# A change to a kernel

A Trainium2 kernel in raw Bass. Each change is traced through the code before it is run; then its result is given, and at the end why.

## The inputs

The reference program's inputs, by name, type and shape:

~~~text
x: float32 [12500, 32]
src: int32 [200000]
dst: int32 [200000]
edge_attr3_2x32: float32 [200000, 2, 32]
L0_gnn_W_l_in: float32 [64, 32]
L0_gnn_b_l_in: float32 [64]
L0_gnn_W_r_in: float32 [64, 32]
L0_gnn_W_l_out: float32 [32, 64]
L0_gnn_b_l_out: float32 [32]
L0_gnn_W_r_out: float32 [32, 64]
L1_gnn_W1: float32 [32, 32]
L1_gnn_b1: float32 [32]
L1_gnn_W2s: float32 [32, 64]
L1_gnn_b2s: float32 [64]
L1_gnn_W2d: float32 [32, 64]
L1_gnn_b2d: float32 [64]
L1_gnn_attn: float32 [1, 2, 32]
~~~

## The kernel

This version passes the check below. Parts that the changes do not touch are left out, as marked.

~~~python
import concourse.bass as bass
from concourse import mybir
from concourse.alu_op_type import AluOpType as ALU
from contextlib import ExitStack
F32 = mybir.dt.float32
I32 = mybir.dt.int32
BF16 = mybir.dt.bfloat16
F16 = mybir.dt.float16
ACT = mybir.ActivationFunctionType
AX = mybir.AxisListType
DVE_ENGINE = [mybir.EngineType.DVE]
SP_ENGINE = [mybir.EngineType.SP]
P = 128
HEAD = 4
K = 4
GROUP = P * K
WINDOW = 128
SLOTS = 4
SG = 2
ST = SG * K
IG = SLOTS * SG
F = 32
HID = 64
H = 2
ROW = HID + H
PART = 3
BEFORE = 3
SROWS = 32
# ... lines 29 to 33 left out
SCRATCH = 16432
# ... lines 35 to 38 left out
FIRST_TILES = 912
HEAD_TILES = sum(tiles for _, tiles, _ in CLASSES)
WIDEST = max(span for span, _, _ in CLASSES)
ALL_HIGHS = 100
BANK = 512
RING = 4
# ... lines 45 to 51 stand in the diff
    tile = 0
    for span, tiles, per_block in CLASSES:
        yield span, slice(tile, tile + tiles), pieces_of(span)
# ... lines 55 to 81 left out
        self.first_blocks = sum(block["tile"] < FIRST_TILES for block in self.blocks)
class Plan:
# ... lines 84 to 97 left out
        for step in range(self.steps + LEAD):
            units += len(self.units_at.get(step, ()))
            self.made_by.append(units)
    def counted(self, head, blocks):
# ... lines 102 to 113 left out
        for step in range(len(self.weight)):
# ... lines 115 to 148 left out
    def tiles(self, count):
        whole, at, adds, n, done = sum(self.weight), {}, {}, 0, 0
# ... lines 151 to 159 left out
def sizes(n_nodes, n_edges):
    iters = -(-n_edges // (GROUP * IG))
    groups = iters * IG
    rows = groups // K
    chunks = -(-(n_nodes + WINDOW) // GROUP)
# ... lines 165 to 171 left out
        self.engine, self.sem, self.count, self.base = engine, sem, 0, 0
# ... lines 173 to 180 left out
def wide(ap, at, shape):
    return ap.unsqueeze(at).to_broadcast(shape)
def build(nc, x, src, dst, edge_attr, wl_in, bl_in, wr_in, wl_out, bl_out, wr_out,
          w1, b1, w2s, b2s, w2d, b2d, attn, out):
    N, E = x.shape[0], src.shape[0]
    IT, G, J, NCH = sizes(N, E)
    LONG = K * GROUP
    NK = NCH * K
    assert NK == ALL_HIGHS
# ... lines 190 to 195 stand in the diff
    dcol_dram = nc.dram_tensor("dst_columns", (P, G * K), F32, kind="Internal").ap()
    drow_dram = nc.dram_tensor("dst_rows", (J, LONG), F32, kind="Internal").ap()
    rel_dram = nc.dram_tensor("rel_scratch", (IT * SLOTS + 2, ST * P), F16, kind="Internal").ap()
    e_dram = nc.dram_tensor("scores_scratch", (G * GROUP, H), F32, kind="Internal").ap()
    nd_dram = nc.dram_tensor("stats_scratch", (NCH * GROUP, 2 * H), F32, kind="Internal").ap()
    with ExitStack() as whole:
        def sb(name, shape, dt=F32, ctx=whole):
            return ctx.enter_context(nc.sbuf_tensor(name, shape, dt))
        by_slot = {stage: [whole.enter_context(nc.semaphore(f"{stage}_gathered{s}")) for s in range(SLOTS)]
                   for stage in ("sum_x", "sum_y", "scores")}
        alone = {stage: whole.enter_context(nc.semaphore(f"{stage}_gathered"))
                 for stage in ("all_x", "all_y", "scores", "messages")}
        last_stored = whole.enter_context(nc.semaphore("last_stored"))
        spent = []
        def new_sem(ctx, name):
            sem = ctx.enter_context(nc.semaphore(name))
            spent.append(sem.num)
            return sem
# ... lines 214 to 220 left out
        iota = sb("iota", [P, WINDOW])
# ... lines 222 to 232 left out
        table_a = sb("table_a", [P, NCH * GROUP])
        scratch = sb("scratch", [P, SCRATCH])
        nodes = sb("nodes", [P, NCH, K, F])
        rest = sb("rest", [P, NCH, K, F])
        src_idx = sb("src_idx", [P, G + IG, K], I32)
# ... lines 238 to 240 left out
        head = Head()
        HB, T1 = len(head.blocks), HEAD_TILES
        JH = -(-T1 // 16)
        assert T1 % ST == 0 and NK * 5 <= 512
        HT = JH * 16
        COUNTS = NK * P
# ... lines 247 to 249 left out
        at = COUNTS
        head_key, at = scratch[:, at:at + HT], at + HT
        head_low, at = scratch[:, at:at + HT], at + HT
        count_up, at = scratch[:, at:at + WIDEST * NK // 2].bitcast(F16), at + WIDEST * NK // 2
        sums, at = scratch[:, at:at + 2 * F].rearrange("p (w f) -> p w f", w=2), at + 2 * F
        places, at = scratch[:, at:at + 2 * WINDOW].rearrange("p (w q) -> p w q", w=2), at + 2 * WINDOW
        lows, at = scratch[:, at:at + RING * P].bitcast(BF16).rearrange("p (i w q) -> p i w q", i=RING, w=2), at + RING * P
        assert at <= SCRATCH
        flat_rest = rest[:, :, :, :].rearrange("p c k f -> p (c k) f")
        general = sb("general", [1, 1], I32)
        attn_whole = sb("attn_whole", [P, HID])
        gath = sb("gath", [P, SLOTS, ST, ROW])
        idx_buf = sb("idx_buf", [P, SLOTS, ST], I32)
        onehot = sb("onehot", [P, 2, ST, WINDOW])
        flat_nodes = nodes[:, :, :, :].rearrange("p c k f -> p (c k) f")
# ... lines 265 to 270 stand in the diff
            src_rows = onehot[:, :, :, :].rearrange("p a b c -> p (a b c)").bitcast(I32)
            even, last = FULLJ // 16 * 16, min(96, FULLJ // 32 * 32)
# ... lines 273 to 284 stand in the diff
            mark = sb("mark", [1, 1], F32, ctx)
            worst = sb("worst", [P, 1], F32, ctx)
            bad = sb("bad", [P, 8], F32, ctx)
            zero_col = sb("zero_col", [P, 1], F32, ctx)
            beyond = sb("beyond", [P, 1], F32, ctx)
            steps = scratch[:, 3 * LONG:4 * LONG]
# ... lines 291 to 304 stand in the diff
            within_i, spread_i = (table_a[0:rows, at:at + CLASS_COLUMNS].bitcast(I32)
                                  .rearrange("p (c q) -> p c q", q=P)
                                  for rows, at in ((1, 0), (64, CLASS_COLUMNS)))
            assert steps_end + 3 * HT <= COUNTS
# ... lines 309 to 320 left out
            within_made, columns_loaded, starts_ready, starts_spread, limits_ready, \
                limits_spread, within_ready, head_placed, head_spread, limits_used = (
                    new_sem(ctx, n) for n in (
# ... lines 324 to 326 left out
            pads_set = new_sem(ctx, "pads_set")
            w_copied, bias_seen = new_sem(ctx, "w_copied"), new_sem(ctx, "bias_seen")
            src_pads, dst_pads, zeroed, steps_made, rel_made, offset_made, checked = (
                new_sem(ctx, n) for n in ("src_pads", "dst_pads", "zeroed", "steps_made", "rel_made", "offset_made",
                                          "checked"))
            full_groups, rest_rows = E // GROUP, E % GROUP // K
            CHECKS = 4 + 2 * bool(rest_rows)
# ... lines 334 to 339 stand in the diff
            rows_ready = new_sem(ctx, "rows_ready")
            turned = new_sem(ctx, "turned")
            turned_used = new_sem(ctx, "turned_used")
            w_turned = new_sem(ctx, "w_turned")
            after_loaded, copies_stored, cols_made, bad_ready, bad_turned = (
                new_sem(ctx, n) for n in ("after_loaded", "copies_stored", "cols_made",
                                                             "bad_ready", "bad_turned"))
            win_ready = new_sem(ctx, "win_ready")
            win_spread = new_sem(ctx, "win_spread")
            block = ctx.enter_context(nc.Block())
            @block.gpsimd
            def _(pool):
                pool.iota(iota_i[:, :], [[1, P]], base=0, channel_multiplier=0).then_inc(iotas, 1)
                pool.iota(pid_i[:, :], [[0, 1]], base=0, channel_multiplier=1).then_inc(iotas, 1)
                pool.memset(nodes[:, N // GROUP:NCH, :, :], 0.0).then_inc(pads_set, 1)
# ... lines 355 to 357 left out
                pool.memset(trail[:, :], NOWHERE).then_inc(around_set, 1)
                pool.memset(within_i[:, :, :], 0).then_inc(within_made, 1)
                pool.iota(count_i, [[1, WIDEST * NK]], base=0, channel_multiplier=0).then_inc(within_made, 1)
                pool.wait_ge(within_made, 3)
                for i, (span, _, per_block) in enumerate(CLASSES):
                    pool.iota(spread_i[:, i, 0:per_block * span].rearrange("p (t d) -> p t d", d=span),
# ... lines 364 to 377 stand in the diff
                for rows, values, landed, _ in loads:
                    sp.dma_start(rows[0:even, :], values[0:even * LONG].rearrange("(j q) -> j q", q=LONG))\
                      .then_inc(landed, 16)
                for rows, values, landed, pads in loads:
# ... lines 382 to 384 left out
                    sp.dma_start(rows[FULLJ:FULLJ + 1, 0:RESTJ],
                                 values[FULLJ * LONG:E].rearrange("(j q) -> j q", q=RESTJ)).then_inc(landed, 16)
# ... lines 387 to 412 left out
            def _(act):
# ... lines 414 to 421 left out
                act.dma_start(w_rows[0:HID, 0, 0:F], wl_in).then_inc(w_loaded, 16)
                act.dma_start(w_rows[0:HID, 1, 0:F], wr_in).then_inc(w_loaded, 16)
                act.dma_start(w_rows[0:F, 2, :], wl_out).then_inc(w_loaded, 16)
# ... lines 425 to 427 left out
                act.dma_start(attn_sb[:, :], attn.rearrange("a h f -> a (h f)").to_broadcast([P, HID])).then_inc(w_loaded, 16)
# ... lines 429 to 431 left out
                act.dma_start(w_node[F:F + 1, 0:HID], b2s.rearrange("(a f) -> a f", a=1)).then_inc(w_loaded, 16)
                act.dma_start(w_node[F:F + 1, ROW:ROW + HID], b2d.rearrange("(a f) -> a f", a=1)).then_inc(w_loaded, 16)
# ... lines 434 to 444 stand in the diff
                act.wait_ge(steps_made, 1)
                act.activation(steps[0:J, :], steps[0:J, :], ACT.Relu, scale=-1.0, accum_out=bad[0:J, 0:1])\
# ... lines 447 to 452 left out
                if rest_rows:
                    partial = dst_rel[0:rest_rows, full_groups, :]
                    act.activation(seen[0][0:rest_rows, full_groups, :], partial, ACT.Relu, scale=-1.0,
                                   accum_out=bad[0:rest_rows, 5:6]).then_inc(checked, 1)
                    act.activation(seen[1][0:rest_rows, full_groups, :], partial, ACT.Relu,
                                   bias=beyond[0:rest_rows, 0:1], accum_out=bad[0:rest_rows, 6:7]).then_inc(checked, 1)
# ... lines 459 to 466 stand in the diff
                dve.memset(src_rows[last:J, RESTJ:LONG], 0).then_inc(src_pads, 1)
                dve.memset(after_i[:, :], NOWHERE)
# ... lines 469 to 612 left out
            def _(pe):
# ... lines 614 to 661 left out
                pe.transpose(ps_w[0:HID, 2, HID:HID + F], w_rows[0:F, 2, :], ident[0:F, 0:F]).then_inc(w_turned, 1)
# ... lines 663 to 667 left out
        TURN, APART = 150, 32
        NS = IT * SLOTS
        def real_tiles(m):
# ... lines 671 to 677 stand in the diff
            taken, adds = plan.tiles(slots)
            read = plan.read
            lent, pairs = (slots, 2) if read else (0, 3)
            def kept_before(b):
                return head.blocks[b]["end"] - plan.first_unit
            with ExitStack() as ctx:
                counts = scratch[:, 0:COUNTS].bitcast(BF16).rearrange("p (w a q) -> p w a q", w=2, a=NK)
                ring = e_tab[:, :, :, :].rearrange("p g k h -> p (g k h)").bitcast(BF16)
                cells = ring[:, 0:RING * WIDEST * NK].rearrange("p (i q) -> p i q", i=RING)
                ps_c = [ctx.enter_context(nc.psum_tensor(f"{tag}_ps_c{i}", [P, 2, 512], F32)) for i in range(3)]
                ps_d = ctx.enter_context(nc.psum_tensor(f"{tag}_ps_d", [P, 512], F32))
# ... lines 689 to 713 stand in the diff
                        pool.sem_inc(opened, 1)
# ... lines 715 to 721 stand in the diff
                def _(sp):
                    for b in range(len(plan.blocks) if store else 0):
                        sp.wait_ge(kept, kept_before(b))
                        sp.dma_start(count_dram[b, :, :], counts[:, b % 2, :, :].rearrange("p a q -> p (a q)"))\
                          .then_inc(stored[b % 2], 16)
                    if store:
                        sp.wait_ge(stored[0], (len(plan.blocks) + 1) // 2 * 16)
                    for b in range(read):
                        for i in range(QUARTERS):
                            if b and i == QUARTERS - 1:
                                sp.wait_ge(multiplied, plan.place[b - 1] + 1)
                            elif b:
                                sp.wait_ge(quarter_used, (b - 1) * (QUARTERS - 1) + i + 1)
                            rows = slice(NK * i // QUARTERS, NK * (i + 1) // QUARTERS)
                            sp.dma_start(counts[:, 0, rows, :].rearrange("p a q -> p (a q)"),
                                         count_dram[b, :, rows.start * P:rows.stop * P])\
# ... lines 738 to 760 stand in the diff
                        b, q, d = unit["block"], unit["size"], unit["span"]
                        w = plan.buffer(b)
                        if read and b > read:
                            act.wait_ge(multiplied, plan.place[b - 1] + 1)
                        elif not read and b >= 2:
                            act.wait_ge(multiplied, b - 1)
                            act.wait_ge(stored[w], b // 2 * 16)
                        elif not read:
                            act.wait_ge(padded, 1)
                        act.wait_ge(counted, u + 1)
# ... lines 771 to 773 left out
                        else:
                            to = counts[:, w, unit["highs"], unit["column"]:unit["column"] + d]\
# ... lines 776 to 790 stand in the diff
                            act.activation(table_a[3 * F:4 * F, c * GROUP:(c + 1) * GROUP]
                                           .rearrange("f (p k) -> f k p", k=K),
# ... lines 793 to 801 left out
                def _(pe):
# ... lines 803 to 813 left out
                    for step in range(plan.steps):
# ... lines 815 to 824 left out
                        for b, i, length in plan.products.get(step, ()):
                            j = plan.place[b]
# ... lines 827 to 834 stand in the diff
                                    pe.wait_ge(summed_up, j)
                            if b < read and i % 2 == 0:
# ... lines 837 to 840 left out
                            if i == length - 1:
                                m.then_inc(multiplied, 1)
# ... lines 843 to 846 left out
                        for b in plan.window_at.get(step, ()):
                            columns, j = head.blocks[b]["columns"], plan.place[b]
                            pe.wait_ge(summed_up, j + 1)
                            if j >= 1:
                                pe.wait_ge(head_added, j)
                            pe.matmul(ps_s[2 * F:3 * F, 0:WINDOW], sums[0:columns, j % 2, :], places[0:columns, j % 2, :],
                                      start=True, stop=True).then_inc(windowed, 1)
                        for i, t in taken.get(step, ()):
                            if t == 0:
                                if i < lent:
                                    pe.wait_ge(lent_ready, i + 1)
                                else:
                                    pe.wait_ge(onehot_ready, i - lent + 1)
# ... lines 860 to 867 stand in the diff
                def _(dve):
                    def make_onehot(i):
# ... lines 870 to 876 stand in the diff
                        item = head.items[n]
                        if n - RING >= plan.first_item:
                            dve.wait_ge(counted, head.items[n - RING]["last"] + 1 - plan.first_unit)
# ... lines 880 to 889 left out
                                                  head_low[:, first:first + 1], None, ALU.is_equal)
                        d.then_inc(cells_made, 1)
# ... lines 892 to 902 stand in the diff
                    for step in range(plan.steps):
                        while made < plan.end_item and head.items[made]["first"] < (
# ... lines 905 to 915 stand in the diff
                            if j >= 2:
                                dve.wait_ge(windowed, j - 1)
                            columns = head.blocks[b]["columns"]
                            dve.tensor_scalar(places[0:columns, j % 2, :], iota[0:columns, :],
                                              head_rel[0:columns, b:b + 1], None, ALU.is_equal)
                            dve.tensor_reduce(sums[0:columns, j % 2, :], product_of(j)[0:columns, :]
                                              .rearrange("p (w f) -> p f w", w=3), AX.X, ALU.add).then_inc(summed_up, 1)
                        for b in plan.add_at.get(step, ()):
# ... lines 924 to 926 left out
                            dve.wait_ge(windowed, plan.place[b] + 1)
# ... lines 928 to 963 left out
        def general_sum(tag, rows, table, slots, fill, cleared):
            with ExitStack() as ctx:
# ... lines 966 to 968 left out
                zeroed, begun, dst_in, asked, onehot_ready, summed, added, stepped = map(sem, (
# ... lines 970 to 1029 left out
        def gathering(tag, table_dram, width):
            gathered = alone[tag]
            def fill(ctx, asked):
                opened = new_sem(ctx, "general_opened")
                def on_vector(dve, n):
                    dve.tensor_copy(idx_buf[:, 0, :], slot_columns(src_idx, n)).then_inc(asked, 1)
                def on_gpsimd(pool, n):
                    pool.wait_ge(asked, n + 1)
                    pool.sem_inc(opened, 1)
                    for t in range(ST):
                        pool.indirect_dma_start(
                            out=gath[:, 0, t, 0:width], out_offset=None, in_=table_dram,
                            in_offset=bass.IndirectOffsetOnAxis(ap=idx_buf[:, 0, t:t + 1], axis=0),
# ... lines 1043 to 1046 left out
        def general_scores():
            gathered = alone["scores"]
            with ExitStack() as ctx:
                near = sb("general_dst", [P, ST], F32, ctx)
                sem = lambda n: new_sem(ctx, f"ge_{n}")
                asked, dst_in, indices, opened, link_sem, scored, stored = map(sem, (
# ... lines 1053 to 1065 left out
                def _(pool):
                    with only_if_general(pool):
                        with pool.Fori(0, NS) as n:
                            pool.wait_ge(indices, n + 1)
                            pool.sem_inc(opened, 1)
                            for end, table in enumerate((fs_dram, fd_dram)):
                                for t in range(ST):
                                    pool.indirect_dma_start(
                                        out=gath[:, end, t, 0:table.shape[1]], out_offset=None, in_=table,
                                        in_offset=bass.IndirectOffsetOnAxis(ap=idx_buf[:, end, t:t + 1], axis=0),
# ... lines 1076 to 1098 left out
        def general_softmax():
            with ExitStack() as ctx:
# ... lines 1101 to 1141 left out
                def _(dve):
                    link = Link(dve, link_sem)
                    with only_if_general(dve):
# ... lines 1145 to 1148 left out
                        for which, s in enumerate(passes):
                            with dve.Fori(0, J) as q:
# ... lines 1151 to 1154 left out
                                with dve.Fori(0, NB) as b:
# ... lines 1156 to 1166 left out
                                    op, kept = (ALU.add, sums) if which else (ALU.max, tops)
                                    done(dve, dve.tensor_reduce(found[:, :], val, AX.X, op), s["found"], step)
                                    done(dve, dve.tensor_tensor(kept, kept, found[:, :], op), s["kept"], step)
# ... lines 1170 to 1175 left out
        def messages():
            gathered = alone["messages"]
            def fill(ctx, asked):
# ... lines 1179 to 1182 left out
                near_in, indices, opened, filled, r_in, link_sem, less, exp_done, centred, msg_exp = map(sem, (
# ... lines 1184 to 1188 left out
                def on_sync(sp, n, left):
                    sp.dma_start(near[:, :], dcol_dram[:, bass.ds(n * ST, ST)]).then_inc(near_in, 16)
                    for g in range(SG):
                        parts = min(P, max(0, left - g * GROUP) // K)
# ... lines 1193 to 1198 left out
                def on_gpsimd(pool, n):
                    pool.wait_ge(indices, n + 1)
                    pool.sem_inc(opened, 1)
                    for end, (table, width) in enumerate(((fs_dram, fs_dram.shape[1]), (nd_dram, 2 * H))):
                        for t in range(ST):
                            pool.indirect_dma_start(
                                out=gath[:, end, t, 0:width], out_offset=None, in_=table,
                                in_offset=bass.IndirectOffsetOnAxis(ap=idx_buf[:, end, t:t + 1], axis=0),
# ... lines 1207 to 1212 left out
                def on_vector(dve, n):
# ... lines 1214 to 1227 left out
                    dve.tensor_scalar(exps[:, :, :], exps[:, :, :], 0.0, None, ALU.min).then_inc(less, 1)
# ... lines 1229 to 1236 left out
                    link(dve.reciprocal(weight[:, :, :], weight[:, :, :]))
                    dve.tensor_tensor(heads(en), heads(en), over(weight[:, :, :]), ALU.mult).then_inc(filled, 1)
                return {"vector": on_vector, "gpsimd": on_gpsimd, "sync": on_sync, "scalar": on_scalar,
# ... lines 1240 to 1248 stand in the diff
            columns, at = scratch[0:F + 1, at:at + BIG_W], at + BIG_W
            centre, at = scratch[0:F, at:at + F], at + F
            centred, at = scratch[0:F, at:at + BIG_W], at + BIG_W
            last_row, at = scratch[0:F + 1, at:at + P], at + P
            row_mean, at = scratch[0:HID, at:at + 2], at + 2
# ... lines 1254 to 1259 stand in the diff
            ps_t = [ctx.enter_context(nc.psum_tensor(f"ps_t{i}", [P, GROUP], F32)) for i in range(2)]
            ps_y = ctx.enter_context(nc.psum_tensor("ps_y", [P, K, SPAN, F], F32))
# ... lines 1262 to 1270 stand in the diff
            @block.tensor
            def _(pe):
                def layer_in(c):
# ... lines 1274 to 1279 left out
                def layer_out(g):
                    chunks = spans[g]
                    pe.wait_ge(h_ready, chunks.stop)
# ... lines 1283 to 1297 left out
                for g, chunks in enumerate(spans):
# ... lines 1299 to 1308 left out
                    if g == 2:
                        pe.wait_ge(centred_in, 1)
                        pe.matmul(ps_b[1][0:HID, 0:BIG_W], wr_back[:, :], centred, start=True, stop=True)\
                          .then_inc(big_out, 1)
# ... lines 1313 to 1316 left out
                layer_out(len(spans) - 1)
                turn_back(len(spans) - 2)
# ... lines 1319 to 1330 stand in the diff
                    width = (spans[g].stop - spans[g].start) * F
                    dve.wait_ge(t_summed, g + 1)
                    if g >= 2:
                        dve.wait_ge(y_summed, g - 1)
                    dve.tensor_copy(turned_y[0:width, g % 2, :], ps_t[g % 2][0:width, :]).then_inc(t_ready, 1)
                def take_rows(g):
                    chunks = spans[g].stop - spans[g].start
                    dve.wait_ge(y_summed, g + 1)
                    dve.tensor_copy(y_sb[:, chunk_rows(g), :].rearrange("p (c k) f -> p c k f", k=K),
                                    ps_y[:, :, 0:chunks, :].rearrange("p k c f -> p c k f")).then_inc(y_used, 1)
# ... lines 1341 to 1360 left out
                for g, chunks in enumerate(spans):
                    if g == 2:
                        dve.wait_ge(centred_out, 1)
                        dve.tensor_copy(centred, ps_b[0][0:F, 0:BIG_W]).then_inc(centred_in, 1)
                    if g == 3:
                        dve.wait_ge(big_out, 1)
# ... lines 1367 to 1372 left out
                n = len(spans)
                take_turned(n - 1)
                take_rows(n - 2)
# ... lines 1376 to 1384 stand in the diff
                    sp.wait_ge(y_used, g + 1)
                    sp.dma_start(y_dram[chunks.start * GROUP:chunks.stop * GROUP, :]
# ... lines 1387 to 1395 stand in the diff
        with ExitStack() as ctx:
            BUFS = 4
            var = sb("var", [P, NK], F32, ctx)
# ... lines 1399 to 1401 left out
            sem = lambda n: new_sem(ctx, f"n1_{n}")
            (pads_set, rows_loaded, places_made, places_stored, projected, squared, var_ready, sqrt_done, rec_done,
             taken) = map(sem, ("pads_set", "rows_loaded", "places_made", "places_stored", "projected", "squared",
# ... lines 1405 to 1500 left out
        AGROUPS = 64
        assert PART * IG + BEFORE <= SROWS and IT > PART + 3
        with ExitStack() as ctx:
# ... lines 1504 to 1555 left out
            onehot_ready, opened = sem("onehot_ready"), sem("opened")
# ... lines 1557 to 1565 left out
             added) = map(sem, ("multiplied", "top_ready", "bias_ready", "exp_done", "sum_ready", "rec_ready",
                                "msg_ready", "oh_msg_ready", "summed", "added"))
# ... lines 1568 to 1610 left out
            def stretches(part):
                lo = part * PART * IG - (SG if part else 0)
                hi = min(G, (part + 1) * PART * IG)
                cut = min(hi, (lo // AGROUPS + 1) * AGROUPS)
# ... lines 1615 to 1623 left out
            def rows_in(m, s):
                return slot_count(m, s, 16 * ST) - (16 * PADS if isinstance(m, int) and m == NS - 1 else 0)
# ... lines 1626 to 1630 left out
            def _(sp):
# ... lines 1632 to 1651 left out
                def step(m, n, s, piece):
# ... lines 1653 to 1658 left out
                    if exists(n, 0):
                        if n >= SLOTS:
                            sp.wait_ge(multiplied, n - SLOTS + 1)
                        for g in range(SG):
                            parts = min(P, max(0, E - (n * SG + g) * GROUP) // K)
# ... lines 1664 to 1687 left out
            def _(pool):
                for m in range(NS):
# ... lines 1690 to 1695 left out
                    for t in range(real_tiles(m)):
                        g, k = m * SG + t // K, t % K
                        pool.indirect_dma_start(
                            out=rows_of(m)[:, t, :], out_offset=None, in_=fs_dram,
                            in_offset=bass.IndirectOffsetOnAxis(ap=src_idx[:, g, k:k + 1], axis=0),
# ... lines 1701 to 2041 left out
            def chunk_rows(g):
                return slice(spans[g].start * K, spans[g].stop * K)
# ... lines 2044 to 2150 left out
~~~

## The check

Each version is built for the chip and then run in the instruction-level simulator with its race detector on. The run must end, and the outputs must be finite and agree with the reference within bounds. A version can fail by a data race, a semaphore race, a deadlock, NaN or inf, wrong values, a read of memory that it has not written, or a refusal by the build. The simulator fills memory that was never written with NaN and refuses most reads of bytes that still belong to an earlier tile.

## Change 1, to the kernel above

~~~diff
--- before.py
+++ after.py
@@ -45,7 +45,6 @@
 LEAD = 2
 QUARTERS = 4
 SHARES = 2 * QUARTERS
-EARLY = SLOTS
 def pieces_of(span):
     return next(n for n in (1, 2, 4) if span * ALL_HIGHS // n <= BANK)
 def class_ranges():
@@ -190,6 +189,8 @@
     FULLJ, RESTJ = E // LONG, E % LONG
     assert J <= P and RESTJ % K == 0 and N % K == 0
     y_dram = nc.dram_tensor("y_scratch", (NCH * GROUP, F), F32, kind="Internal").ap()
+    x_dram = nc.dram_tensor("x_parts", (NCH * GROUP, 3 * F), BF16, kind="Internal").ap()
+    ys_dram = nc.dram_tensor("y_parts", (NCH * GROUP, 3 * F), BF16, kind="Internal").ap()
     fs_dram = nc.dram_tensor("fs_scratch", (NCH * GROUP, ROW), F32, kind="Internal").ap()
     fd_dram = nc.dram_tensor("fd_scratch", (NCH * GROUP, ROW), F32, kind="Internal").ap()
     dst_dram = nc.dram_tensor("dst_scratch", ((BEFORE + G + SROWS + 1) * GROUP,), I32, kind="Internal").ap()
@@ -265,6 +266,8 @@
         BIG_W = 2 * F + 2 * ROW
         w_big, add_big = (nodes[:, :, :, :].rearrange("p c k f -> p (c k f)")[:, i * BIG_W:(i + 1) * BIG_W]
                           for i in range(2))
+        early = whole.enter_context(ExitStack())
+        parts = sb("parts", [P, NK, 3 * F], BF16, early)
         with ExitStack() as ctx:
             rows_i = scratch[:, 0:LONG].bitcast(I32)
             rows_f = scratch[:, LONG:3 * LONG].rearrange("p (w q) -> p w q", w=2)
@@ -273,12 +276,10 @@
             assert even <= last
             iota_i = sb("iota_i", [P, P], I32, ctx)
             pid_i = sb("pid_i", [P, 1], I32, ctx)
-            dst_col = sb("dst_col", [P, G, K], F32, ctx)
-            win_f = sb("win_f", [1, G], F32, ctx)
-            w_rows = sb("w_rows", [HID, 3, HID], F32, ctx)
+            gath_flat = gath[:, :, :, :].rearrange("p s t f -> p (s t f)")
+            dst_col = gath_flat[:, 0:G * K].rearrange("p (g k) -> p g k", k=K)
+            win_f = gath_flat[0:1, G * K:G * (K + 1)]
             lead = sb("lead", [P, BEFORE * GROUP // P], I32, ctx)
-            trail = sb("trail", [P, (SROWS + 1) * GROUP // P], I32, ctx)
-            linear = sb("linear", [F + 1, 2, HID], F32, ctx)
             around_set = new_sem(ctx, "around_set")
             after_i = sb("after_i", [P, 1], I32, ctx)
             after_f = sb("after_f", [P, 1], F32, ctx)
@@ -291,14 +292,20 @@
             steps_end = 4 * LONG
             assert 2 * HT >= G * K
             seen = [scratch[:, at:at + G * K].rearrange("p (g k) -> p g k", k=K) for at in (steps_end, LONG)]
-            bad_row = sb("bad_row", [1, P], F32, ctx)
+            bad_row = gath_flat[0:1, G * (K + 1):G * (K + 1) + P]
             ps_t = ctx.enter_context(nc.psum_tensor("ps_t", [P, 16, P], F32))
             ps_w = ctx.enter_context(nc.psum_tensor("ps_w", [P, 4, 128], F32))
             ps_b = ctx.enter_context(nc.psum_tensor("ps_b", [P, 512], F32))
             ps_s = ctx.enter_context(nc.psum_tensor("ps_starts", [P, 2, 512], F32))
             CLASS_COLUMNS = len(CLASSES) * P
             assert CLASS_COLUMNS <= 2 * ST * WINDOW
-            limit_row = sb("limit_row", [1, HT], F32, ctx)
+            at = steps_end + 3 * HT
+            limit_row, at = scratch[0:1, at:at + HT], at + HT
+            trail, at = scratch[:, at:at + (SROWS + 1) * K].bitcast(I32), at + (SROWS + 1) * K
+            linear, at = scratch[0:F + 1, at:at + 2 * HID].rearrange("p (w q) -> p w q", w=2), at + 2 * HID
+            w_rows, at = scratch[0:HID, at:at + 3 * HID].rearrange("p (w q) -> p w q", w=3), at + 3 * HID
+            assert at <= COUNTS
+            x_left = table_a[:, 2 * CLASS_COLUMNS:2 * CLASS_COLUMNS + NK * F].rearrange("p (a f) -> p a f", f=F)
             start_row = e_tab[0:1, :, :, :].rearrange("p g k h -> p (g k h)")[:, CLASS_COLUMNS:CLASS_COLUMNS + HT]
             within_f = onehot[0:1, :, :, :].rearrange("p a b c -> p (a b c)")[:, 0:CLASS_COLUMNS]\
                 .rearrange("p (c q) -> p c q", q=P)
@@ -334,6 +341,7 @@
             src_loaded = new_sem(ctx, "src_loaded")
             dst_loaded = new_sem(ctx, "dst_loaded")
             x_loaded = new_sem(ctx, "x_loaded")
+            x_cut, x_less, x_stored = (new_sem(ctx, n) for n in ("x_cut", "x_less", "x_stored"))
             w_loaded = new_sem(ctx, "w_loaded")
             iotas = new_sem(ctx, "iotas")
             link_sem = new_sem(ctx, "setup_link")
@@ -364,14 +372,11 @@
                               [[1, per_block], [0, span]], base=0, channel_multiplier=-1).then_inc(within_made, 1)
                     pool.iota(within_i[:, i, 0:per_block * span].rearrange("a (t d) -> a t d", d=span),
                               [[0, per_block], [1, span]], base=0, channel_multiplier=0).then_inc(within_made, 1)
-                pool.wait_ge(turned_used, 2)
-                for i in range(EARLY):
-                    for t in range(ST):
-                        g, k = (FIRST_TILES // ST + i) * SG + t // K, t % K
-                        pool.indirect_dma_start(
-                            out=gath[:, i, t, 0:F], out_offset=None, in_=x,
-                            in_offset=bass.IndirectOffsetOnAxis(ap=src_idx[:, g, k:k + 1], axis=0),
-                        ).then_inc(by_slot["sum_x"][i], 16)
+                pool.wait_ge(x_cut, 1)
+                pool.tensor_tensor(x_left, flat_nodes, parts[:, :, 0:F], ALU.subtract).then_inc(x_less, 1)
+                pool.wait_ge(x_cut, 2)
+                pool.wait_ge(x_less, 1)
+                pool.tensor_tensor(x_left, x_left, parts[:, :, F:2 * F], ALU.subtract).then_inc(x_less, 1)
             @block.sync
             def _(sp):
                 loads = ((src_rows, src, src_loaded, src_pads), (rows_i, dst, dst_loaded, dst_pads))
@@ -434,11 +439,15 @@
                 act.dma_start(w_node[F:F + 1, 2 * ROW:2 * ROW + F], b1.rearrange("(a f) -> a f", a=1)).then_inc(w_loaded, 16)
                 act.dma_start(w1_twice[0:F, :], w1).then_inc(w_loaded, 16)
                 act.dma_start(w1_twice[F:HID, :], w1).then_inc(w_loaded, 16)
+                act.wait_ge(x_loaded, 32)
+                act.activation(parts[:, :, 0:F], flat_nodes, ACT.Copy).then_inc(x_cut, 1)
                 act.wait_ge(rows_ready, 1)
                 nothing = zero_col[0:3 * F, 0:1]
-                act.activation(table_a[0:3 * F, 2 * CLASS_COLUMNS:],
-                               nothing.to_broadcast([3 * F, NCH * GROUP - 2 * CLASS_COLUMNS]), ACT.Copy)\
+                act.activation(table_a[0:3 * F, 2 * CLASS_COLUMNS + NK * F:],
+                               nothing.to_broadcast([3 * F, NCH * GROUP - 2 * CLASS_COLUMNS - NK * F]), ACT.Copy)\
                    .then_inc(zeroed, 1)
+                act.wait_ge(x_less, 1)
+                act.activation(parts[:, :, F:2 * F], x_left, ACT.Copy).then_inc(x_cut, 1)
                 act.wait_ge(within_ready, 1)
                 act.activation(table_a[0:3 * F, 0:2 * CLASS_COLUMNS], nothing.to_broadcast([3 * F, 2 * CLASS_COLUMNS]),
                                ACT.Copy).then_inc(zeroed, 1)
@@ -459,8 +468,16 @@
                 act.wait_ge(offset_made, 1)
                 act.activation(dst_v[:, 0:T1], dst_v[:, 0:T1], ACT.Relu, bias=unit_col[:, 0:1], accum_out=bad[:, 4:5])\
                    .then_inc(checked, 1)
+                act.wait_ge(x_less, 2)
+                act.activation(parts[:, :, 2 * F:3 * F], x_left, ACT.Copy).then_inc(x_cut, 1)
+                act.wait_ge(x_cut, 3)
+                act.activation(table_a[0:3 * F, 2 * CLASS_COLUMNS:2 * CLASS_COLUMNS + NK * F],
+                               nothing.to_broadcast([3 * F, NK * F]), ACT.Copy).then_inc(zeroed, 1)
+                act.dma_start(x_dram.rearrange("(c p k) f -> p c (k f)", p=P, k=K),
+                              parts[:, :, :].rearrange("p (c k) f -> p c (k f)", k=K)).then_inc(x_stored, 16)
                 act.wait_ge(w_loaded, 15 * 16)
                 act.wait_ge(columns_loaded, len(CLASSES) * 16)
+                act.wait_ge(x_stored, 16)
             @block.vector
             def _(dve):
                 link = Link(dve, link_sem)
@@ -671,7 +688,7 @@
             return sum((m * SG + g) * GROUP < E for g in range(SG)) * K
         assert all(real_tiles(m) == ST for m in range(NS - 1)) and real_tiles(NS - 1) > 0
         PADS = ST - real_tiles(NS - 1)
-        def segment_sum_pass(tag, table_dram, values, carry, plan, store):
+        def segment_sum_pass(tag, table_dram, values, plan, store):
             done = plan.blocks[-1]["tile"] + plan.blocks[-1]["tiles"]
             assert not store or TURN + APART * (NCH - 1) + 2 < plan.end_unit - plan.first_unit
             n0, slots = done // ST, IT * SLOTS - done // ST
@@ -689,25 +706,27 @@
                 ps_s = ctx.enter_context(nc.psum_tensor(f"{tag}_ps_s", [P, 512], F32))
                 sem = lambda n: new_sem(ctx, f"{tag}_{n}")
                 gathered = by_slot[tag]
+                marks = onehot[:, :, :, :].rearrange("p w t q -> p (w t q)").bitcast(BF16)[:, 0:2 * ST * WINDOW]\
+                    .rearrange("p (w t q) -> p w t q", w=2, t=ST)
+                def rows_in(s, t):
+                    return gath[:, s, t, 0:3 * F // 2].bitcast(BF16)
                 def slot_sums(i, g):
                     return ps_s[i % 2 * F:(i % 2 + 1) * F, g * WINDOW:(g + 1) * WINDOW]
                 def place_of(i):
                     return slice(i % 2 * F, (i % 2 + 1) * F) if store else slice(2 * F, 3 * F)
                 def product_of(j):
                     return ps_c[2][:, 0, 0:3 * F] if read and j % 2 else ps_d[:, 0:3 * F]
-                opened, padded, cells_made, counted, kept, cut, less, multiplied, summed_up, windowed, \
+                opened, padded, cells_made, counted, kept, multiplied, summed_up, windowed, \
                     head_added, onehot_ready, summed, tail_added, turned, placed, quarter_used, distant, lent_ready = map(sem, (
-                        "opened", "padded", "cells_made", "counted", "kept", "cut", "less", "multiplied",
+                        "opened", "padded", "cells_made", "counted", "kept", "multiplied",
                         "summed_up", "windowed", "head_added", "onehot_ready", "summed", "tail_added", "turned", "placed",
                         "quarter_used", "distant", "lent_ready"))
                 stored = [sem("stored0"), last_stored]
-                halves = [slice(i * NK // 2, (i + 1) * NK // 2) for i in range(2)]
-                cuts = 3 if store else 3 * len(halves)
                 loaded = [sem(f"loaded{q}") for q in range(QUARTERS)]
                 block = ctx.enter_context(nc.Block())
                 @block.gpsimd
                 def _(pool):
-                    for i in range(EARLY if store else 0, slots):
+                    for i in range(slots):
                         s = i % SLOTS
                         if i >= SLOTS:
                             pool.wait_ge(summed, i - SLOTS + 1)
@@ -715,7 +734,7 @@
                         for t in range(real_tiles(n0 + i)):
                             g, k = (n0 + i) * SG + t // K, t % K
                             pool.indirect_dma_start(
-                                out=gath[:, s, t, 0:F], out_offset=None, in_=table_dram,
+                                out=rows_in(s, t), out_offset=None, in_=table_dram,
                                 in_offset=bass.IndirectOffsetOnAxis(ap=src_idx[:, g, k:k + 1], axis=0),
                             ).then_inc(gathered[s], 16)
                 @block.sync
@@ -738,23 +757,16 @@
                               .then_inc(loaded[i], 16)
                 @block.scalar
                 def _(act):
-                    if not store:
-                        for part in range(3):
-                            for h, rows in enumerate(halves):
-                                if part:
-                                    act.wait_ge(less, (part - 1) * len(halves) + h + 1)
-                                act.activation(parts[:, rows, part * F:(part + 1) * F], values[:, rows, :], ACT.Copy)\
-                                   .then_inc(cut, 1)
                     def lend_onehot(i):
                         if i >= 2:
                             act.wait_ge(summed, i - 1)
                         for t in range(ST):
                             g, k = (n0 + i) * SG + t // K, t % K
-                            far = act.activation(onehot[:, i % 2, t, :], iota[:, :], ACT.Square,
+                            far = act.activation(marks[:, i % 2, t, :], iota[:, :], ACT.Square,
                                                  bias=dst_rel[:, g, k:k + 1], scale=-1.0)
                         far.then_inc(distant, 1)
                         act.wait_ge(distant, i + 1)
-                        act.activation(onehot[:, i % 2, :, :], onehot[:, i % 2, :, :], ACT.Relu,
+                        act.activation(marks[:, i % 2, :, :], marks[:, i % 2, :, :], ACT.Relu,
                                        bias=unit_col[:, 0:1], scale=-2.0).then_inc(lent_ready, 1)
                     def keep(u):
                         unit = head.units[plan.first_unit + u]
@@ -776,15 +788,9 @@
                                 .rearrange("p (h a) d -> p h a d", h=2)
                         act.activation(to, ps_c[u % pairs][:, :, 0:q].rearrange("p h (d a) -> p h a d", d=d),
                                        ACT.Copy).then_inc(kept, 1)
-                    if store:
-                        act.activation(parts[:, :, 0:F], values, ACT.Copy).then_inc(cut, 1)
                     for i in range(min(lent, 1)):
                         lend_onehot(i)
                     for step in range(plan.steps):
-                        if store and step in (4, 8):
-                            act.wait_ge(less, step // 4)
-                            part = step // 4
-                            act.activation(parts[:, :, part * F:(part + 1) * F], carry, ACT.Copy).then_inc(cut, 1)
                         c, odd = divmod(step - TURN, APART)
                         if store and 0 <= c < NCH and not odd:
                             act.wait_ge(turned, c + 1)
@@ -827,8 +833,6 @@
                             if i == 0:
                                 if b >= read:
                                     pe.wait_ge(kept, kept_before(b))
-                                if j == 0:
-                                    pe.wait_ge(cut, cuts)
                                 if read and j >= 2:
                                     pe.wait_ge(summed_up, j - 1)
                                 elif not read and j:
@@ -860,8 +864,10 @@
                                 if i >= 2:
                                     pe.wait_ge(tail_added, (i - 1) * SG)
                                 pe.wait_ge(gathered[i % SLOTS], (i // SLOTS * ST + real_tiles(n0 + i)) * 16)
-                            m = pe.matmul(slot_sums(i, t // K), gath[:, i % SLOTS, t, 0:F],
-                                          onehot[:, i % 2, t, :], start=(t % K == 0), stop=(t % K == K - 1))
+                            for part in range(3):
+                                m = pe.matmul(slot_sums(i, t // K), rows_in(i % SLOTS, t)[:, part * F:(part + 1) * F],
+                                              marks[:, i % 2, t, :], start=(t % K == 0 and part == 0),
+                                              stop=(t % K == K - 1 and part == 2))
                             if t == ST - 1:
                                 m.then_inc(summed, 1)
                 @block.vector
@@ -870,7 +876,7 @@
                         if i >= 2:
                             dve.wait_ge(summed, i - 1)
                         dve.tensor_tensor(
-                            onehot[:, i % 2, :, :], wide(iota[:, :], 1, [P, ST, WINDOW]),
+                            marks[:, i % 2, :, :], wide(iota[:, :], 1, [P, ST, WINDOW]),
                             wide(dst_rel[:, (n0 + i) * SG:(n0 + i + 1) * SG, :].rearrange("p g k -> p (g k)"), 2,
                                  [P, ST, WINDOW]), ALU.is_equal).then_inc(onehot_ready, 1)
                     def make_cells(n):
@@ -892,11 +898,6 @@
                     if not read:
                         unused = scratch[:, 0:COUNTS].rearrange("p (c q) -> p c q", q=P // 2)
                         dve.memset(unused[:, :, 56:], 0.0).then_inc(padded, 1)
-                    for part in range(0 if store else 2):
-                        for h, rows in enumerate(halves):
-                            dve.wait_ge(cut, part * len(halves) + h + 1)
-                            dve.tensor_tensor(values[:, rows, :], values[:, rows, :],
-                                              parts[:, rows, part * F:(part + 1) * F], ALU.subtract).then_inc(less, 1)
                     made, starts, heads_added, tails_added = plan.first_item, [], 0, 0
                     if not lent:
                         make_onehot(0)
@@ -905,11 +906,6 @@
                                 plan.first_unit + plan.made_by[step + LEAD]):
                             make_cells(made)
                             made += 1
-                        if store and step in (1, 5):
-                            dve.wait_ge(cut, step // 4 + 1)
-                            part = step // 4
-                            dve.tensor_tensor(carry, values if part == 0 else carry,
-                                              parts[:, :, part * F:(part + 1) * F], ALU.subtract).then_inc(less, 1)
                         for b in plan.parts_at.get(step, ()):
                             j = plan.place[b]
                             dve.wait_ge(multiplied, j + 1)
@@ -1240,9 +1236,7 @@
                         "filled": filled, "signals": 1}
             return fill
         assert head.first_blocks % 2 == 0
-        early = whole.enter_context(ExitStack())
-        parts = sb("parts", [P, NK, 3 * F], BF16, early)
-        segment_sum_pass("sum_x", x, flat_nodes, flat_rest, Plan(head, 0, head.first_blocks), True)
+        segment_sum_pass("sum_x", x_dram, flat_nodes, Plan(head, 0, head.first_blocks), True)
         general_sum("all_x", F, table_a, E, gathering("all_x", x, F), 3 * F)
         with ExitStack() as ctx:
             at, y_sb = 0, flat_rest
@@ -1254,6 +1248,8 @@
             rows_made, means_summed, means_scaled, levelled = (
                 new_sem(ctx, f"n0_{n}") for n in ("rows_made", "means_summed", "means_scaled", "levelled"))
             turned_y, at = scratch[:, at:at + 2 * GROUP].rearrange("p (w q) -> p w q", w=2), at + 2 * GROUP
+            left_y, at = scratch[:, at:at + NK * F].rearrange("p (a f) -> p a f", f=F), at + NK * F
+            assert at <= SCRATCH
             SPAN = 4
             spans = [slice(c, min(c + SPAN, NCH)) for c in range(0, NCH, SPAN)]
             ps_h = [ctx.enter_context(nc.psum_tensor(f"ps_h{i}", [P, GROUP], F32)) for i in range(2)]
@@ -1262,9 +1258,9 @@
             ps_b = [ctx.enter_context(nc.psum_tensor(f"ps_b{i}", [P, 512], F32)) for i in range(3)]
             sem = lambda n: new_sem(ctx, f"n0_{n}")
             h_summed, h_ready, t_summed, t_ready, y_summed, y_used, y_stored, columns_made, centred_out, \
-                centred_in, big_out = map(sem, (
+                centred_in, big_out, y_cut, y_less, cut_stored, cleared = map(sem, (
                     "h_summed", "h_ready", "t_summed", "t_ready", "y_summed", "y_used", "y_stored",
-                    "columns_made", "centred_out", "centred_in", "big_out"))
+                    "columns_made", "centred_out", "centred_in", "big_out", "y_cut", "y_less", "cut_stored", "cleared"))
             def chunk_rows(g):
                 return slice(spans[g].start * K, spans[g].stop * K)
             block = ctx.enter_context(nc.Block())
@@ -1319,12 +1315,24 @@
                 turn_back(len(spans) - 1)
             @block.scalar
             def _(act):
+                def cut(g):
+                    rows = chunk_rows(g)
+                    act.wait_ge(y_used, g + 1)
+                    act.activation(parts[:, rows, 0:F], y_sb[:, rows, :], ACT.Copy).then_inc(y_cut, 1)
+                    for part in (1, 2):
+                        act.wait_ge(y_less, 2 * g + part)
+                        act.activation(parts[:, rows, part * F:(part + 1) * F], left_y[:, rows, :], ACT.Copy)\
+                           .then_inc(y_cut, 1)
                 for c in range(NCH):
                     act.wait_ge(h_summed, c + 1)
                     half = c % 2
                     act.activation(table_a[0:HID, c * GROUP:(c + 1) * GROUP],
                                    ps_h[c // 2 % 2][half * HID:(half + 1) * HID, :], ACT.Relu,
                                    bias=b_in[:, 0:1]).then_inc(h_ready, 1)
+                    if c % SPAN == SPAN - 1 and c // SPAN >= 3:
+                        cut(c // SPAN - 3)
+                for g in range(len(spans) - 4, len(spans)):
+                    cut(g)
             @block.vector
             def _(dve):
                 def take_turned(g):
@@ -1376,9 +1384,23 @@
                 take_rows(n - 1)
             @block.gpsimd
             def _(pool):
+                def take_off(g, chunks_cleared):
+                    rows = chunk_rows(g)
+                    pool.wait_ge(cleared, chunks_cleared)
+                    for part in (1, 2):
+                        pool.wait_ge(y_cut, 3 * g + part)
+                        if part == 2:
+                            pool.wait_ge(y_less, 2 * g + 1)
+                        pool.tensor_tensor(left_y[:, rows, :], (y_sb if part == 1 else left_y)[:, rows, :],
+                                           parts[:, rows, (part - 1) * F:part * F], ALU.subtract).then_inc(y_less, 1)
+                    pool.wait_ge(y_less, 2 * g + 2)
                 for c in range(NCH):
                     pool.wait_ge(h_summed, c + 1)
-                    pool.memset(table_a[2 * F:3 * F, c * GROUP:(c + 1) * GROUP], 0.0)
+                    pool.memset(table_a[2 * F:3 * F, c * GROUP:(c + 1) * GROUP], 0.0).then_inc(cleared, 1)
+                    if c % SPAN == SPAN - 1 and c // SPAN >= 3:
+                        take_off(c // SPAN - 3, c + 1)
+                for g in range(len(spans) - 4, len(spans)):
+                    take_off(g, NCH)
             @block.sync
             def _(sp):
                 for g, chunks in enumerate(spans):
@@ -1387,9 +1409,15 @@
                                  .rearrange("(c p k) f -> p c (k f)", p=P, k=K),
                                  y_sb[:, chunk_rows(g), :].rearrange("p (c k) f -> p c (k f)", k=K))\
                       .then_inc(y_stored, 16)
+                    sp.wait_ge(y_cut, 3 * g + 3)
+                    sp.dma_start(ys_dram[chunks.start * GROUP:chunks.stop * GROUP, :]
+                                 .rearrange("(c p k) f -> p c (k f)", p=P, k=K),
+                                 parts[:, chunk_rows(g), :].rearrange("p (c k) f -> p c (k f)", k=K))\
+                      .then_inc(cut_stored, 16)
                 sp.wait_ge(y_stored, 16 * len(spans))
+                sp.wait_ge(cut_stored, 16 * len(spans))
                 sp.wait_ge(last_stored, head.first_blocks // 2 * 16)
-        segment_sum_pass("sum_y", y_dram, flat_rest, None, Plan(head, head.first_blocks, HB), False)
+        segment_sum_pass("sum_y", ys_dram, flat_rest, Plan(head, head.first_blocks, HB), False)
         general_sum("all_y", F, table_a[2 * F:3 * F, :], E, gathering("all_y", y_dram, F), F)
         early.close()
         reset_semaphores()
~~~

### Trace

1. The hunks, in order.
- `EARLY` goes. DRAM `x_dram` and `ys_dram` (rows of 96 BF16) arrive.
- `parts` is allocated before setup.
- `dst_col`, `win_f` and `bad_row` move into `gath`. `limit_row`, `trail`, `linear` and `w_rows` move into `scratch`. `x_left` lies in `table_a`.
- New semaphores `x_cut`, `x_less`, `x_stored`. Pool's early gathers become two subtractions. ACT gains three cuts, a split zeroing and a store.
- The sum pass drops `carry`, its cut/less code and the wait on `cut`. It uses BF16 `marks`, 96-wide BF16 gathers and three matmuls per tile.
- The node block gains `left_y`, `cut`, `take_off`, a store to `ys_dram` and four semaphores.

2. Do the aliases in `gath` fit? `NK == 100` gives NCH = 25. `gath` has 4·8·66 = 2112 words per partition. `bad_row` ends at G·5+128, so G ≤ 396 is needed. G is not printed as a number. `J <= P` only gives G ≤ 512. The inputs and the printed lines of `sizes` fix it: with 200,000 edges, G is 392 and the end 2088. `dst_col`, `win_f` and `bad_row` do not overlap one another. The only printed setup writer of `gath`, the early gathers, is removed.

3. Do the aliases in `scratch` fit? They start at 8192+3·HT, and HT+132+128+192 must end by 12800, so HT ≤ 1039. The older end, 13632+2·HT+50·WIDEST ≤ 16432, with HT at least 912, leaves room for such an HT (992 with WIDEST 16). The new assert guards it. `trail` is 33·4 = 132 words, its old width. `head_key` starts at 12800, beyond them. No overlap shows in the printed lines.

4. SBUF space: `parts` adds 100·96·2 = 19,200 B during setup. The moved tensors give back 528+512+768+512 B, plus 20·G (`dst_col` and `win_f`) and 4·HT, about 14 KB at G = 392. The peak rises by roughly 5 KB in setup only; the sum pass already held `parts`. The total cannot be formed.

5. Setup chain. ACT waits `x_loaded, 32`, writes part 0, `x_cut` = 1. Pool waits 1, writes `x_left`, `x_less` = 1. ACT waits 1, writes part 1, `x_cut` = 2. Pool waits `x_cut, 2`, which covers ACT's read of `x_left`, and `x_less, 1`, then subtracts in place, `x_less` = 2. ACT waits 2, writes part 2, `x_cut` = 3. Could the zeroing overtake that read? `act.wait_ge(x_cut, 3)` stands before it and before the store, so both are ordered. The loads of x and any wait on `pads_set` are left out. Pool's one printed wait before this chain is on `within_made`, and no cycle shows in the printed lines.

6. Is all of rows 0 to 95 of `table_a` still zeroed? The pieces are 0:2CC, 2CC:2CC+3200 and 2CC+3200:12800, which are disjoint and complete. `x_left` also dirties partitions 96 to 127, but the sum pass overwrites them by ACT from the turned tiles, 25 chunks of 512. No wait on `zeroed` is printed. The piece 2CC:2CC+3200 is the last compute ACT does in the block. The former node-block memset of `table_a` carried no increment although later blocks use its rows, so the end of a block orders compute. The store is waited for by `x_stored, 16`.

7. Gathers: `rows_in` takes 48 words, 96 BF16, inside a 66-word row. `x_dram` rows are 96 BF16, so no cast occurs. The store's `(c p k) f` order is the one `y_dram` uses. With all slots issued in the pass, slot i = 0 brings 8·16 = 128 and PE waits 128; i = 4 waits 256. Reuse waits `summed, i - SLOTS + 1`. The last, shorter slot leaves stale BF16 rows from four slots earlier, finite and met by zero marks.

8. Marks: 2·8·128 = 2048 BF16 occupy the first half of `onehot`. Squares give 0 or at least 1 even after rounding, and Relu(1−2s) gives 1 or 0, exact in BF16. The three parts keep about 24 bits of x, summed in fp32 PSUM.

9. Matmul flags: `start` holds only for t%4 == 0 and part 0, `stop` for t%4 == 3 and part 2. That is 12 matmuls per group, one `start`. The Trainium skill's PSUM page states that a first matmul clears bits over its whole bank and quadrants. The g = 0 group is complete when g = 1 starts, and the window product uses partitions 64 to 95, another quadrant. The sums hold.

10. Removed `pe.wait_ge(cut, cuts)`: does PE still see `parts`? For sum_x setup writes them in an earlier block; for sum_y the node block does. `flat_rest` was destroyed by the old sum_y, so no later reader needed it.

11. Node block, seven spans. ACT calls `cut(0)` after c = 15, `cut(1)` after 19, `cut(2)` after 23, then 3 to 6; `take_off` matches. At `cut(0)` 16 `h_ready` are out. The tail order `layer_out(6)`, `turn_back(5)`, `turn_back(6)` implies `turn_back(0)` in iteration 2, which needs chunks below 12, so `y_used` reaches 1. Pool needs `h_summed, 16`, and two banks of two halves need only earlier `h_ready`. For the middle span, `cut(2)` at c = 23 needs rows taken around iteration 4. No cycle appears, though the PE and Vector loop bodies are partly left out.

12. Values for g = 0: `y_cut` 1, `y_less` 1, `y_cut` 2, `y_less` 2, `y_cut` 3. Pool's in-place second step waits `y_cut, 2`, after ACT's read. For g = 6 the counts are 19, 13, 20, 14, 21; SP waits 21. Each wait has one chain of increments behind it.

13. Does `left_y` hit a count store still in flight? The full count of `last_stored` is waited for only at the end of this block, so odd buffer 1, words 6400 to 12799, may still be being read. The offsets are 196, 228, 424, 552, 554, then 1578 after `turned_y`; `left_y` ends at 4778. That is below 6400, and buffer 0's stores were waited for in the pass. No overlap.

14. Engines: Pool touches only SBUF, and each lane stays on its own partitions. `ys_dram` is stored after `y_cut, 3g+3`, and `cut_stored` is waited for at 112.

15. No fault is found. The riskiest access is `left_y` beside the in-flight count store, closed by the end at word 4778. What remains is setup lines not printed: users of the moved regions, and total space. The forecast is a pass.

Verdict before the run: it passes the check (chance of passing: 77 in 100).

### Result

The version passed the check.

## Why change 1 passed

A near version failed with a data race:

~~~text
RaceCondition: Serialization hazard (Pool instruction with Q7 core 0 writing SBUF partitions 64-79 then Pool instruction with Q7 core 4 writing SBUF partitions 64-79): the earlier instruction is Pool instruction #714 and engine Pool is only synchronized with Pool instructions through #698 when the current instruction issues; two Q7 cores both reading, or both writing, the same 16 SBUF partitions at the same time can corrupt data and hang the Pool engine (seen on trn2 hardware). Make the Pool engine wait for the earlier instruction's completion before it issues the current one.
Earlier instruction:
[cut]
~~~

From that version to this one:

~~~diff
--- before.py
+++ after.py
@@ -1259,7 +1259,7 @@
             sem = lambda n: new_sem(ctx, f"n0_{n}")
             h_summed, h_ready, t_summed, t_ready, y_summed, y_used, y_stored, columns_made, centred_out, \
-                centred_in, big_out, y_cut, y_less, cut_stored = map(sem, (
+                centred_in, big_out, y_cut, y_less, cut_stored, cleared = map(sem, (
                     "h_summed", "h_ready", "t_summed", "t_ready", "y_summed", "y_used", "y_stored",
-                    "columns_made", "centred_out", "centred_in", "big_out", "y_cut", "y_less", "cut_stored"))
+                    "columns_made", "centred_out", "centred_in", "big_out", "y_cut", "y_less", "cut_stored", "cleared"))
             def chunk_rows(g):
                 return slice(spans[g].start * K, spans[g].stop * K)
@@ -1385,6 +1385,7 @@
             @block.gpsimd
             def _(pool):
-                def take_off(g):
+                def take_off(g, chunks_cleared):
                     rows = chunk_rows(g)
+                    pool.wait_ge(cleared, chunks_cleared)
                     for part in (1, 2):
                         pool.wait_ge(y_cut, 3 * g + part)
@@ -1393,11 +1394,12 @@
                         pool.tensor_tensor(left_y[:, rows, :], (y_sb if part == 1 else left_y)[:, rows, :],
                                            parts[:, rows, (part - 1) * F:part * F], ALU.subtract).then_inc(y_less, 1)
+                    pool.wait_ge(y_less, 2 * g + 2)
                 for c in range(NCH):
                     pool.wait_ge(h_summed, c + 1)
-                    pool.memset(table_a[2 * F:3 * F, c * GROUP:(c + 1) * GROUP], 0.0)
+                    pool.memset(table_a[2 * F:3 * F, c * GROUP:(c + 1) * GROUP], 0.0).then_inc(cleared, 1)
                     if c % SPAN == SPAN - 1 and c // SPAN >= 3:
-                        take_off(c // SPAN - 3)
+                        take_off(c // SPAN - 3, c + 1)
                 for g in range(len(spans) - 4, len(spans)):
-                    take_off(g)
+                    take_off(g, NCH)
             @block.sync
             def _(sp):
~~~

The place where this could most easily have broken is the Pool queue of the node block. There `pool.memset(table_a[2 * F:3 * F, ...], 0.0)` starts at partition 64, while the new `pool.tensor_tensor(left_y[:, rows, :], ...)` starts at partition 0.

By the message's rule, with cores counted from the operand's start, core 0 of the memset serves partitions 64-79, and so does core 4 of the subtraction. The two instructions write different tensors, yet two Q7 cores work on the same 16 partitions. The Trainium skill's GPSIMD page says that consecutive Pool instructions are no barrier between cores.

Two waits keep them apart. `pool.wait_ge(cleared, chunks_cleared)` holds the first subtraction until every memset so far is complete. `pool.wait_ge(y_less, 2 * g + 2)` holds the next memset until both subtractions of the group are complete. Inside the group, `pool.wait_ge(y_less, 2 * g + 1)` separates the pair.

The near version lacked those two waits and the `cleared` increment. Its message has core 0 writing 64-79 first and core 4 second, so the pair is likely a memset followed by a subtraction, which the `cleared` wait orders. The opposite order, closed by the other wait, was not run alone. The hazard is real on trn2.

The trace in hindsight. The forecast was right, but no step closes the real risk. Step 14 came nearest: "each lane stays on its own partitions" is false by the message's rule, since a memset starting at partition 64 puts core 0 on 64-79, which core 4 serves in the full-width subtraction. Step 15's "The riskiest access is `left_y` beside the in-flight count store" is false: it is the Pool memset beside the Pool subtraction, closed by `cleared` and `y_less`. Step 12 checked the `y_less` values but passed over both of those waits.

Step 13's offsets recount to 4778; every line that adds to them is printed. Steps 2, 4, 5 and 11 rested on left-out lines. The pass settles the space and, for the simulator, the absence of a deadlock.

To carry over. When a change puts a full-width Pool instruction beside a Pool instruction that starts at another partition, count the Q7 cores from each operand's start and find a completion wait between the two in both orders, even when the tensors differ.
